# A change to a kernel

A Trainium2 kernel in raw Bass. Each change is traced through the code before it is run; then its result is given, and at the end why.

## The inputs

From the reference program:

~~~python
kernel_name = 'mk_xattn_ffn_d2_seqx_r4_6cc0a0'
~~~

The reference program's inputs, by name, type and shape:

~~~text
x: float32 [4, 512, 256]
ctx_768: float32 [4, 1024, 192]
L0_xattn_w_q: float32 [256, 1024]
L0_xattn_w_k: float32 [192, 1024]
L0_xattn_w_v: float32 [192, 1024]
L0_xattn_w_o: float32 [1024, 256]
L0_xattn_b_o: float32 [256]
L0_ffn_gate_weight: float32 [32, 256]
L0_ffn_e_score_correction_bias: float32 [32]
L0_ffn_experts_gate_up: float32 [32, 256, 256]
L0_ffn_experts_down: float32 [32, 256, 128]
L0_ffn_shared_gate_w: float32 [256, 256]
L0_ffn_shared_up_w: float32 [256, 256]
L0_ffn_shared_down_w: float32 [256, 256]
L1_xattn_Wq: float32 [256, 1024]
L1_xattn_Wk: float32 [192, 1024]
L1_xattn_Wv: float32 [192, 1024]
L1_xattn_Wo: float32 [1024, 256]
L1_xattn_bo: float32 [256]
L1_ffn_up: float32 [8, 512, 256]
L1_ffn_gate: float32 [8, 512, 256]
L1_ffn_down: float32 [8, 256, 512]
L1_ffn_router: float32 [8, 256]
L1_ffn_w_up_s: float32 [512, 256]
L1_ffn_w_gate_s: float32 [512, 256]
L1_ffn_w_down_s: float32 [256, 512]
~~~

## The kernel

This version passes the check below. Parts that the changes do not touch are left out, as marked.

~~~python
import concourse.bass as bass
from concourse import mybir
from contextlib import ExitStack
F32 = mybir.dt.float32
F32R = mybir.dt.float32r
I32 = mybir.dt.int32
ALU = mybir.AluOpType
ACT = mybir.ActivationFunctionType
AX = mybir.AxisListType
ds = bass.ds
P = 128
BATCH, SEQ, DIM = 4, 512, 256
SKV, CTXD = 1024, 192
HEADS, DH = 16, 64
TOK = BATCH * SEQ
NT = TOK // P
KD = DIM // P
HP = HEADS // 2
QT = SEQ // P
KVT = SKV // P
WCOL = (KD + 2) * P + DIM
VCOL = 4 * P
MCOL = 2 * KD * P + DIM
BANK = 512
BLK = TOK // BANK
# ... lines 26 to 31 left out
SORTED = LAYERS[1]
TILES = NT + SORTED["experts"] - 1
# ... lines 34 to 36 left out
ECOL = GATE_UP + SORTED["per"] * DIM
WIDE = DIM + 1
def build(nc, x, ctx_top, ctx_bot, layer_in, out):
# ... lines 40 to 42 left out
    with stack:
        def sb(where, name, shape, dt=F32):
            return where.enter_context(nc.sbuf_tensor(name, shape, dt))
        def sems(where, prefix, names):
            return {n: where.enter_context(nc.semaphore(f"{prefix}_{n}")) for n in names.split()}
        ident = sb(stack, "ident", [P, P])
        ones = sb(stack, "ones", [P, DH])
        xnT_hi = sb(stack, "xnT_hi", [P, KD, TOK], F32R)
        xnT_lo = sb(stack, "xnT_lo", [P, KD, TOK], F32R)
        xres = sb(stack, "xres", [P, NT, DIM])
        ctx_stage = sb(stack, "ctx_stage", [P, SKV])
        ctx_scope = stack.enter_context(scope())
        ctx_hi = sb(ctx_scope, "ctx_hi", [P, 2, SKV], F32R)
        ctx_lo = sb(ctx_scope, "ctx_lo", [P, 2, SKV], F32R)
        ctx_hl = sb(ctx_scope, "ctx_hl", [P, 2, SKV], F32R)
        first_chunk = ctx_stage[:, 0:MCOL]
        sorted_rows = ctx_stage[:, 0:2 * WIDE].rearrange("p (t d) -> p t d", d=WIDE)
        rt_stage = ctx_stage[:, MCOL:MCOL + KD * LAYERS[0]["experts"]]
# ... lines 61 to 70 stand in the diff
                                          "mt mrow mdma qk exp acc total inv pv norm ohi olo out added staged chi clo "
                                          "raw1 raw2 pad stat link var sqrt scale xn xn_even tr xhi xlo kept acc1")
        def attention_phase(tag, weights, value_weights, bias, xres, prefetch, source=None, again=False, keep=False, clear=()):
            with scope() as s:
                raw = sb(s, tag + "raw", [P, WCOL])
                raw_v = sb(s, tag + "raw_v", [P, VCOL])
                w_split = sb(s, tag + "w_split", [P, 2, 2, WCOL], F32R)
                wv = sb(s, tag + "wv", [P, 2, VCOL], F32R)
                k_st = sb(s, tag + "k_st", [P, 2, 2, SKV], F32R)
                k_hs = sb(s, tag + "k_hs", [P, 2, 2, SKV], F32R)
                q_hh = sb(s, tag + "q_hh", [P, 2, 2, SEQ], F32R)
                q_lm = sb(s, tag + "q_lm", [P, 2, 2, SEQ], F32R)
                v = sb(s, tag + "v", [P, 2, KVT, 2 * P])
                probs = sb(s, tag + "probs", [P, 2, KVT, SEQ])
                psums = sb(s, tag + "psums", [P, 2, SEQ])
                row_max = sb(s, tag + "row_max", [P, QT, 32 + 1])
                inv = sb(s, tag + "inv", [P, SEQ])
                o_split = sb(s, tag + "o_split", [P, 2, SEQ], F32R)
                bias_sb = sb(s, tag + "bias_sb", [P, DIM])
# ... lines 90 to 92 left out
                xn = sb(s, tag + "xn", [P, 2, DIM])
                sem = attention_sems | sems(s, tag, "x0 x1 id top bot chi0 clo0 clo1" if source is not None else "")
                flat = probs[:, :, :, :].rearrange("p h n q -> p (h n q)")
                bottom = flat[:, 4 * BANK:6 * BANK]
                xn_first = flat[:, 6 * BANK:8 * BANK].rearrange("p (t d) -> p t d", d=DIM)
                raw_of = {1: flat[:, 14 * BANK:14 * BANK + WCOL], 2: flat[:, 12 * BANK:12 * BANK + WCOL]}
                with nc.Block() as block:
                    O = bank(4)
                    SEGMENTS = BATCH * HP
# ... lines 102 to 105 left out
                    LAST = slice((QT - 1) * P, SEQ)
# ... lines 107 to 126 left out
                    def batches_of(b):
                        return [(c, n * QT) for n, c in enumerate((b + 1, b - 1)) if 0 <= c < BATCH and (n == 0 or c < BATCH - 1)]
                    GROUPS = {}
                    for b in range(BATCH):
                        for place, (c, column) in enumerate(batches_of(b)):
                            for half in range(2):
                                GROUPS[b * HP + 5 + 2 * place + half] = (2 * c + half, column + 2 * half)
# ... lines 134 to 153 left out
                    def prepares(i):
                        return i // HP * 2 + i % HP if i % HP < 2 and (i // HP < BATCH - 1 or again) else None
                    @block.sync
                    def _(sp):
# ... lines 158 to 174 left out
                        def load_weights(n):
                            if n > 2:
                                sp.wait_ge(sem["wlo"], n if n > 3 else 1)
                            sp.dma_start(raw_weights(n), weights[n % HP, :, :]).then_inc(sem[f"raw{n}" if n in raw_of else "raw"], 16)
# ... lines 179 to 188 left out
                        def segment(i):
                            keep_rows(i)
                            n = prepares(i)
                            if n is not None:
                                nb = (i // HP + 1) % BATCH
# ... lines 194 to 212 left out
                            if i + 2 == SEGMENTS:
                                sp.wait_ge(sem["clo"], 2 * (BATCH if again else BATCH - 1))
                                prefetch(sp)
                        if source is not None:
                            sp.dma_start(xres[:, 0:QT, :], source[:, 0:QT, :]).then_inc(sem["x0"], 16)
# ... lines 218 to 225 left out
                        if source is not None:
                            sp.dma_start(xres[:, QT:NT, :], source[:, QT:NT, :]).then_inc(sem["x1"], 16)
# ... lines 228 to 240 left out
                    def _(pool):
# ... lines 242 to 253 left out
                        def segment(i):
                            n = 0
                            heads = range(2 if i + 1 < SEGMENTS else 1)
                            for kv in range(1, KVT):
                                for h in heads:
# ... lines 259 to 262 left out
                                    nc.gpsimd.tensor_tensor(psums[:, h, :], a, probs[:, h, kv, :], ALU.add).then_inc(sem["acc"], 1)
# ... lines 264 to 267 left out
                            if n is not None:
                                part, hi, lo = ((slice(0, P), ctx_hi, ctx_lo), (slice(DH, P), ctx_hl, ctx_hl))[n % 2]
# ... lines 270 to 274 left out
                                nc.gpsimd.tensor_tensor(lo[part, par, :], ctx_stage[part, :], hi[part, par, :], ALU.subtract)\
# ... lines 276 to 297 left out
                                nc.gpsimd.memset(k_hs[DH:DH + 1, par, h, :].bitcast(F32), -1.0).then_inc(sem["one"], 1)
                        pool.wait_ge(sem["one"], 4)
# ... lines 300 to 304 left out
                    def _(act):
# ... lines 306 to 343 left out
                        def normalise(to, b, g, t, n):
                            act.wait_ge(sem["scale"], b + 2)
                            nc.scalar.activation(to, xres[:, 2 * g + t, :], ACT.Identity, bias=shift[:, n:n + 1], scale=rstd[:, n:n + 1])\
# ... lines 347 to 356 left out
                        def high_rows(n, g, place):
                            act.wait_ge(sem["tr"], n + 1)
                            nc.scalar.activation(xnT_hi[:, :, group_columns(g)], group_bank(place), ACT.Copy).then_inc(sem["xhi"], 1)
# ... lines 360 to 421 left out
                    def _(dve):
# ... lines 423 to 445 left out
                        def maximum(i, qt):
# ... lines 447 to 449 left out
                            nc.vector.reduce_max(row_max[:, qt, 0:33:32],
                                                 psum[:, 0:4 * BANK].rearrange("p (h k) -> p h k", h=2), axis=AX.X).then_inc(sem["max"], 1)
# ... lines 452 to 465 left out
                        def last_sums(kvs):
                            for kv in kvs:
# ... lines 468 to 471 left out
                                nc.vector.tensor_tensor(psums[:, 1, :], a, probs[:, 1, kv, :], ALU.add).then_inc(sem["acc1"], 1)
# ... lines 473 to 486 left out
                        def add_output(i):
                            for half in range(2):
                                t = i // HP * QT + 2 * half
                                rows = xres[:, t:t + 2, :].rearrange("p t d -> p (t d)")
# ... lines 491 to 494 left out
                                nc.vector.tensor_tensor(rows, bank_of_output(i, half), rows, ALU.add).then_inc(sem["added"], 1)
                        def statistics(b, step):
# ... lines 497 to 499 left out
                            for t in range(QT):
                                nc.vector.bn_stats(stats[:, column + t, :], xres[:, c * QT + t, :]).then_inc(sem["stat"], 1)
# ... lines 502 to 506 left out
                        def variance(b):
                            c = columns_of(b)
                            me, se, mo, so = (stats[:, c, i] for i in (1, 2, 4, 5))
                            nc.vector.tensor_tensor(total_of[:, c], me, mo, ALU.add).then_inc(sem["link"], 1)
                            nc.vector.tensor_tensor(var[:, c], se, so, ALU.add).then_inc(sem["link"], 1)
                            link(b, 3, nc.vector.tensor_tensor(dif[:, c], me, mo, ALU.subtract))
                            link(b, 4, nc.vector.scalar_tensor_tensor(dif[:, c], dif[:, c], DIM / 4.0, dif[:, c], ALU.mult, ALU.mult))
                            link(b, 5, nc.vector.tensor_tensor(var[:, c], var[:, c], dif[:, c], ALU.add))
                            nc.vector.tensor_scalar(var[:, c], var[:, c], 1.0 / DIM, EPS, ALU.mult, ALU.add).then_inc(sem["var"], 1)
# ... lines 516 to 523 left out
                        def outer_scales(b):
                            c = columns_of(b)
                            link(b, 9, nc.vector.tensor_scalar(dif[:, c], dif[:, c], -0.5, 1.5, ALU.mult, ALU.add))
# ... lines 527 to 529 left out
                        def low_rows(n, g, place):
                            dve.wait_ge(sem["xhi"], n + 1)
                            cols = group_columns(g)
                            nc.vector.tensor_tensor(xnT_lo[:, :, cols], group_bank(place), xnT_hi[:, :, cols], ALU.subtract)\
                                .then_inc(sem["xlo"], 1)
# ... lines 535 to 537 left out
                        def low_context(n):
                            dve.wait_ge(sem["chi0"], n + 1)
                            part, stage, hi, lo = ((slice(0, P), ctx_stage[:, :], ctx_hi, ctx_lo), (slice(DH, P), bottom, ctx_hl, ctx_hl))[n]
                            nc.vector.tensor_tensor(lo[part, 0, half_of(0)], stage[part, half_of(0)], hi[part, 0, half_of(0)], ALU.subtract)\
                                .then_inc(sem["clo0"], 1)
                        def add_bias(b):
# ... lines 544 to 548 left out
                            rows = xres[:, b * QT:(b + 1) * QT, :]
                            nc.vector.tensor_tensor(rows, rows, bias_sb[:, :].unsqueeze(1).broadcast_to([P, QT, DIM]), ALU.add)\
# ... lines 551 to 597 left out
                        for g in range(2):
                            nc.vector.tensor_scalar(xn_first[:, 2 * g, :], xres[:, 2 * g, :], rstd[:, 2 * g:2 * g + 1],
                                                    shift[:, 2 * g:2 * g + 1], ALU.mult, ALU.add).then_inc(sem["xn_even"], 1)
# ... lines 601 to 626 left out
                    def _(pe):
# ... lines 628 to 657 left out
                        def queries(i):
# ... lines 659 to 663 left out
                            if i % HP == 0:
                                pe.wait_ge(sem["xlo"], 2 if i == 0 else number(i - 2) + 1)
                            rows, par = slice(i // HP * SEQ, (i // HP + 1) * SEQ), (i + 1) % 2
# ... lines 667 to 763 left out
                        def output(i, half):
                            n = i + 3
                            if half == 0:
                                if i + 1 in GROUPS:
                                    pe.wait_ge(sem["xlo"], number(i + 1) + 1)
# ... lines 769 to 777 left out
                            for t in range(2):
                                rows = slice((2 * half + t) * P, (2 * half + t + 1) * P)
# ... lines 780 to 841 left out
                        pe.wait_ge(sem["one"], 4)
# ... lines 843 to 848 left out
        expert_sems = sems(stack, "e", "rt pad ready rhi rlo logits copied turned scores step bias const picked counted taken placed "
# ... lines 850 to 857 left out
        def expert_phase(tag, cfg, bias, packed, xres, dispatch=None, prefetch=(None, None), wipe=None, clear=(), ahead=None):
            E, per, G = cfg["experts"], cfg["per"], cfg["groups"]
            chunks = cfg["shared"] + (E * per if dispatch is None else 0)
            with scope() as s:
# ... lines 862 to 872 left out
                xn = sb(s, tag + "xn", [P, NT - TAIL, DIM]) if dispatch is None else dispatch[0][:, TAIL:NT, 0:DIM]
# ... lines 874 to 877 left out
                late = sb(s, tag + "late", [P, TILES * SORTED["experts"]])
# ... lines 879 to 884 left out
                if dispatch is not None:
                    rows, slot_of, expert_of = dispatch
                    index, slots, tile_expert = (sb(s, tag + n, [P, n_]) for n, n_ in
                                                 (("index", TILES), ("slots", NT), ("tile_expert", TILES)))
# ... lines 889 to 898 left out
                sent = [s.enter_context(nc.semaphore(f"{tag}sent{n}")) for n in range(NT)] if dispatch else []
# ... lines 900 to 903 left out
                with nc.Block() as block:
# ... lines 905 to 932 left out
                    def _(sp):
# ... lines 934 to 936 left out
                        if dispatch is not None:
                            sp.dma_start(rows[:, 0:TAIL, 0:DIM], normal[0:TAIL * P, :].rearrange("(t p) d -> p t d", p=P)).then_inc(sem["kept"], 16)
# ... lines 939 to 958 left out
                    def _(pool):
                        pool.sem_inc(sem["wlo"], 2)
                        for part in (rt_hi, rt_lo):
                            nc.gpsimd.memset(part.bitcast(F32), 0.0).then_inc(sem["pad"], 1)
                        if dispatch is not None:
                            nc.gpsimd.iota(rows[:, :, DIM], pattern=[[P, NT]], base=0, channel_multiplier=1,
                                           allow_small_or_imprecise_dtypes=True).then_inc(sem["token"], 1)
# ... lines 966 to 971 left out
                        if wipe is not None:
                            nc.gpsimd.memset(zeros[:, 0:DIM], 0.0).then_inc(sem["zero"], 1)
                            nc.gpsimd.iota(zeros[:, DIM:WIDE], pattern=[[0, 1]], base=TOK, channel_multiplier=1,
# ... lines 975 to 981 left out
                        for u in HELPED:
                            if u % BLK == 2 and u > BLK and u < SHARED_UNITS:
                                low_weights(*divmod(u // BLK + 1, 2))
                            pool.wait_ge(sem["hhi"], u + 1)
                            nc.gpsimd.tensor_tensor(hid_lo[:, u % 4, :], hid[:, u % 2, :], hid_hi[:, u % 4, :], ALU.subtract)\
                                .then_inc(sem["hlo"], 1)
# ... lines 988 to 992 left out
                        if dispatch is not None:
                            pool.wait_ge(sem["placed"], 1)
                            pool.wait_ge(sem["kept"], 16)
                            pool.wait_ge(sem["token"], 1)
                            for t in range(NT):
                                nc.gpsimd.indirect_dma_start(sorted_x, bass.IndirectOffsetOnAxis(ap=slot_of[:, t:t + 1], axis=0),
                                                             rows[:, t, :], None).then_inc(sent[t], 16)
# ... lines 1000 to 1003 left out
                    def _(act):
# ... lines 1005 to 1007 left out
                        def unit(j, u):
                            k = j * ROUND
                            if u % BLK == 2 and not (isinstance(j, int) and (j, u) in ((0, 2), (ROUNDS - 1, ROUND - 2))):
                                c = u // BLK + 1
                                act.wait_ge(sem["down"], k + BLK * c)
                                split(j, c)
                            act.wait_ge(sem["gu"], k + (u + 1))
                            act.wait_ge(sem["mul"], k + (u + 1))
                            nc.scalar.activation(act_g[:, u % 2, :], bank(u % 2), ACT.Silu).then_inc(sem["silu"], 1)
                            act.wait_ge(sem["mul"], k + (u + 3))
                            act.wait_ge(sem["down"], k + (u + 1))
                            nc.scalar.activation(hid_hi[:, u % 4, :], hid[:, u % 2, :], ACT.Copy).then_inc(sem["hhi"], 1)
# ... lines 1020 to 1022 left out
                        def normalise(g):
                            n = 2 * g + 1
                            act.wait_ge(sem["scale"], 1)
                            nc.scalar.activation(xn[:, n, :], xres[:, TAIL + n, :], ACT.Identity, bias=shift[:, n:n + 1],
                                                 scale=rstd[:, n:n + 1]).then_inc(sem["xn_odd"], 1)
                        def high_rows(g):
                            act.wait_ge(sem["tr"], g + 1)
                            nc.scalar.activation(xnT_hi[:, :, group_columns(g)], group_bank(g), ACT.Copy).then_inc(sem["xhi"], 1)
# ... lines 1031 to 1062 left out
                        if ahead is not None:
                            act.wait_ge(sem["placed"], 1)
                            act.wait_ge(sem["gu"], UNITS)
                            ahead[1](act)
                    @block.vector
                    def _(dve):
                        dve.sem_inc(sem["mul"], 2)
                        dve.sem_inc(sem["fma"], 4)
                        def add(j, u):
                            k = j * ROUND
                            dve.wait_ge(sem["down"], k + (u + 5))
                            dve.wait_ge(sem["fma"], k + (u + 1))
                            for n in range(TB):
                                t = (u % BLK) * TB + n
                                acc = xres[:, t, :]
                                last = nc.vector.scalar_tensor_tensor(
                                    acc, bank(4 + 2 * (u % 2) + n // 2)[:, (n % 2) * DIM:(n % 2 + 1) * DIM],
                                    weights_of[:, ds(j * (2 * NT) + ((u // BLK) * NT + t), 1)], acc, ALU.mult, ALU.add)
                            last.then_inc(sem["fma"], 1)
                        def unit(j, u):
                            k = j * ROUND
                            number = k + u if isinstance(j, int) else None
                            dve.wait_ge(sem["silu"], k + (u + 1))
                            if number is not None and number - 2 in HELPED:
                                dve.wait_ge(sem["hlo"], number - 1)
                            nc.vector.tensor_tensor(hid[:, u % 2, :], bank(2 + u % 2), act_g[:, u % 2, :], ALU.mult)\
                                .then_inc(sem["mul"], 1)
                            if number in STEPS:
                                next(choosing, None)
                            if u >= 2:
                                add(j, u - 2)
                            if number in HELPED:
                                return
                            if number == HELPED.stop:
                                dve.wait_ge(sem["hlo"], HELPED.stop)
                            dve.wait_ge(sem["hhi"], k + (u + 1))
                            nc.vector.tensor_tensor(hid_lo[:, u % 4, :], hid[:, u % 2, :], hid_hi[:, u % 4, :], ALU.subtract)\
                                .then_inc(sem["hlo"], 1)
# ... lines 1101 to 1110 left out
                        def pick(v, k, n, eq, gt, sel, start):
# ... lines 1112 to 1120 left out
                            link(nc.vector.reduce_sum(need[:, :], gt[:, :, :], axis=AX.X))
                            link(nc.vector.tensor_scalar(need[:, :], need[:, :], -1.0, float(k), ALU.mult, ALU.add))
                            yield
                            link(nc.vector.tensor_tensor_scan(flat(sel[:, :, :]), flat(start[:, :, :]), flat(eq[:, :, :]), 0.0,
                                                              ALU.mult, ALU.add))
                            link(nc.vector.tensor_tensor(sel[:, :, :], sel[:, :, :], wide(need[:, :], n), ALU.is_le))
                            link(nc.vector.tensor_tensor(eq[:, :, :], eq[:, :, :], sel[:, :, :], ALU.mult))
                            link(nc.vector.tensor_tensor(sel[:, :, :], gt[:, :, :], eq[:, :, :], ALU.add))
                        def sort_tokens():
# ... lines 1130 to 1132 left out
                            link(nc.vector.tensor_tensor_scan(tile_expert[:, :], index[:, :], index[:, :], 0.0, ALU.mult, ALU.add))
                            link(nc.vector.tensor_scalar(index[:, :], tile_expert[:, :], -1.0, None, ALU.add))
# ... lines 1135 to 1138 left out
                            link(nc.vector.tensor_tensor_scan(upto[:, :, :].rearrange("p e t -> p (e t)"),
                                                              over[:, :, :].rearrange("p e t -> p (e t)"),
                                                              held[:, :, :].rearrange("p e t -> p (e t)"), 0.0, ALU.mult, ALU.add))
# ... lines 1142 to 1144 left out
                            link(nc.vector.reduce_sum(tiles[:, :], over[:, :, :], axis=AX.X))
                            link(nc.vector.memset(need[:, 0:E], 1.0))
                            link(nc.vector.tensor_tensor_scan(end[:, :], need[:, 0:E], tiles[:, :], 0.0, ALU.mult, ALU.add))
                            yield
                            link(nc.vector.tensor_tensor(past[:, :, :], end[:, :].unsqueeze(1).broadcast_to([P, TILES, E]),
                                                         index[:, :].unsqueeze(2).broadcast_to([P, TILES, E]), ALU.is_le))
                            link(nc.vector.reduce_sum(tile_expert[:, :], past[:, :, :], axis=AX.X))
                            link(nc.vector.tensor_scalar(expert_of[:, :], tile_expert[:, :], E - 1.0, None, ALU.min))
# ... lines 1153 to 1156 left out
                            link(nc.vector.tensor_tensor(upto[:, :, :], upto[:, :, :],
                                                         tiles[:, :].unsqueeze(2).broadcast_to([P, E, NT]), ALU.add))
                            link(nc.vector.tensor_tensor(gt[:, :, :], gt[:, :, :],
                                                         upto[:, :, :].rearrange("p e t -> p t e"), ALU.add))
                            link(nc.vector.tensor_tensor(gt[:, :, :], gt[:, :, :], sel[:, :, :], ALU.mult))
                            link(nc.vector.reduce_sum(slots[:, :], gt[:, :, :], axis=AX.X))
                            nc.vector.tensor_copy(slot_of[:, :], slots[:, :]).then_inc(sem["placed"], 1)
                        def choose():
                            dve.wait_ge(sem["scores"], 1)
                            if G:
                                dve.wait_ge(sem["bias"], 16)
                                link(nc.vector.tensor_tensor(choice[:, :, :], scores[:, :, :],
                                                             bias_sb[:, :].unsqueeze(1).broadcast_to([P, NT, E]), ALU.add))
                                link(nc.vector.reduce_max(flat(gmax[:, :, :]), flat(choice[:, :, :])
                                                          .rearrange("p (g m) -> p g m", m=E // G), axis=AX.X))
# ... lines 1172 to 1180 left out
                                link(nc.vector.reduce_sum(need[:, :], sel[:, :, :], axis=AX.X))
                                yield
                                link(nc.vector.tensor_scalar(need[:, :], need[:, :], 1e-20, None, ALU.add))
# ... lines 1184 to 1202 left out
                        for n in range(NT - TAIL):
                            nc.vector.bn_stats(stats[:, n, :], xres[:, TAIL + n, :]).then_inc(sem["stat"], 1)
                        dve.wait_ge(sem["stat"], NT - TAIL)
                        me, se, mo, so = (stats[:, :, i] for i in (1, 2, 4, 5))
                        chain(nc.vector.tensor_tensor(total_of[:, :], me, mo, ALU.add))
                        chain(nc.vector.tensor_tensor(var[:, :], se, so, ALU.add))
                        chain(nc.vector.tensor_tensor(dif[:, :], me, mo, ALU.subtract))
                        chain(nc.vector.scalar_tensor_tensor(dif[:, :], dif[:, :], DIM / 4.0, dif[:, :], ALU.mult, ALU.mult))
                        chain(nc.vector.tensor_tensor(var[:, :], var[:, :], dif[:, :], ALU.add))
                        nc.vector.tensor_scalar(var[:, :], var[:, :], 1.0 / DIM, EPS, ALU.mult, ALU.add).then_inc(sem["var"], 1)
# ... lines 1213 to 1218 left out
                        chain(nc.vector.tensor_scalar(dif[:, :], dif[:, :], -0.5, 1.5, ALU.mult, ALU.add))
# ... lines 1220 to 1222 left out
                        for g in range(2):
                            n = 2 * g
                            nc.vector.tensor_scalar(xn[:, n, :], xres[:, TAIL + n, :], rstd[:, n:n + 1], shift[:, n:n + 1],
                                                    ALU.mult, ALU.add).then_inc(sem["xn_even"], 1)
                        for g in range(2):
                            dve.wait_ge(sem["xhi"], g + 1)
                            nc.vector.tensor_tensor(xnT_lo[:, :, group_columns(g)], group_bank(g), xnT_hi[:, :, group_columns(g)],
                                                    ALU.subtract).then_inc(sem["xlo"], 1)
# ... lines 1231 to 1237 left out
                        dve.wait_ge(sem["hlo"], HELPED.stop)
                        rest(dve, unit)
                        add(ROUNDS - 1, ROUND - 2)
                        add(ROUNDS - 1, ROUND - 1)
                    @block.tensor
                    def _(pe):
                        pe.sem_inc(sem["down"], 4)
                        def gate_up(j, u):
                            k, par = j * ROUND, (u // BLK) % 2
                            rows = slice((u % BLK) * BANK, (u % BLK + 1) * BANK)
                            if u % BLK == 0:
                                pe.wait_ge(sem["wlo"], j * 2 + (u // BLK + 3))
                            pe.wait_ge(sem["mul"], k + (u + 1))
                            for g in range(2):
                                n = 0
                                for kd in range(KD):
                                    w = slice((g * KD + kd) * P, (g * KD + kd + 1) * P)
                                    for a, m in ((w_hi, xnT_hi), (w_hi, xnT_lo), (w_lo, xnT_hi)):
                                        last = nc.tensor.matmul(bank(2 * g + u % 2), a[:, par, w], m[:, kd, rows],
                                                                start=n == 0, stop=n == 3 * KD - 1)
                                        n += 1
                            last.then_inc(sem["gu"], 1)
                        def down(j, u):
                            k, par = j * ROUND, (u // BLK) % 2
                            w = slice(2 * KD * P, MCOL)
                            pe.wait_ge(sem["hlo"], k + (u + 1))
                            pe.wait_ge(sem["fma"], k + (u + 3))
                            for n in range(TB):
                                dst = bank(4 + 2 * (u % 2) + n // 2)[:, (n % 2) * DIM:(n % 2 + 1) * DIM]
                                rows = slice(n * P, (n + 1) * P)
                                for m, (a, b) in enumerate(((hid_hi, w_hi), (hid_hi, w_lo), (hid_lo, w_hi))):
                                    last = nc.tensor.matmul(dst, a[:, u % 4, rows], b[:, par, w], start=m == 0, stop=m == 2)
                            last.then_inc(sem["down"], 1)
                        def unit(j, u):
                            gate_up(j, u)
                            if u >= 2:
                                down(j, u - 2)
                        def count():
                            pe.wait_ge(sem["const"], 2)
                            pe.wait_ge(sem["mul"], 2 + COUNTED)
# ... lines 1278 to 1280 left out
                            for part in (slice(0, DH), slice(DH, P)):
                                last = nc.tensor.matmul(bank(0)[part, NT * E:2 * NT * E], ones[:, :], picked, start=True, stop=True)
# ... lines 1283 to 1319 left out
                        pe.wait_ge(sem["xlo"], 2)
# ... lines 1321 to 1323 left out
                        down(0, 0)
                        pe.wait_ge(sem["scores"], 1)
                        down(0, 1)
                        unit(0, 4)
                        if dispatch is not None:
                            gate_up(0, COUNTED)
                            count()
                            down(0, COUNTED - 2)
                            pe.wait_ge(sem["taken"], 2)
                        first_round(pe, unit, COUNTED + (dispatch is not None))
# ... lines 1334 to 1343 stand in the diff
                token = sb(s, tag + "token", [P, TILES], I32)
                xsT_hi = sb(s, tag + "xsT_hi", [P, 2, KD * P], F32R)
                xsT_lo = sb(s, tag + "xsT_lo", [P, 2, KD * P], F32R)
                gated = sb(s, tag + "gated", [P, 2, HID])
                hid = sb(s, tag + "hid", [P, 2, HID])
                hidT_hi = sb(s, tag + "hidT_hi", [P, 2, HID], F32R)
                hidT_lo = sb(s, tag + "hidT_lo", [P, 2, HID], F32R)
                DOWN = per * DIM
                gu_hi, gu_lo = xnT_hi, xnT_lo
                down_hi = sb(s, tag + "down_hi", [P, 2, DOWN], F32R)
# ... lines 1354 to 1360 stand in the diff
                        return not isinstance(r, int) or 0 <= 2 * r + u < TILES
                    def final(r, u):
                        return isinstance(r, int) and 2 * r + u == TILES - 1
                    def run(eng, step):
                        for u in (-1, 0, 1, 2):
                            step(0, u)
                        with eng.Fori(0, LOOP) as r:
                            for u in (3, 4):
                                step(r, u)
                        for u in range(3, TILES + 3 - 2 * LOOP):
                            step(LOOP, u)
                    def expert(eng, r, u):
                        e = eng.value_load(expert_of[0:1, ds(r * 2 + u, 1)], min_val=0, max_val=SORTED["experts"] - 1)
                        return lambda cols: weights[:, ds(e, 1), cols].rearrange("p a c -> p (a c)")
                    DOWN_COLS = slice(GATE_UP, ECOL)
                    @block.sync
                    def _(sp):
                        def load(u):
# ... lines 1379 to 1397 stand in the diff
                            w = expert(nc.gpsimd, 0, u)
                            pool.wait_ge(sem["dhi"], u + 1)
                            nc.gpsimd.tensor_tensor(down_lo[:, u % 2, :], w(DOWN_COLS), down_hi[:, u % 2, :], ALU.subtract)\
                                .then_inc(sem["dlo"], 1)
# ... lines 1402 to 1414 stand in the diff
                                free(u - 3)
                            if u >= 2:
                                store_rows(u - 2)
                    @block.scalar
                    def _(act):
                        def step(r, u):
                            k = r * 2
                            if there(r, u + 1):
                                par = (u + 1) % 2
                                act.wait_ge(sem["xt"], k + (u + 4))
                                act.wait_ge(sem["gu"], k + (u + 2))
                                nc.scalar.activation(xsT_hi[:, par, :], bank(5, KD * P), ACT.Copy).then_inc(sem["xhi"], 1)
                                w = expert(nc.scalar, r, u + 1) if u >= 0 else None
                                for cols in GATE_UP_HALVES if u >= 0 else ():
                                    nc.scalar.activation(gu_hi[:, par, cols], w(cols), ACT.Copy).then_inc(sem["ghi"], 1)
                            if there(r, u):
                                act.wait_ge(sem["gu"], k + (u + 3))
                                act.wait_ge(sem["mul"], k + (u + 1))
                                nc.scalar.activation(gated[:, u % 2, :], bank(u % 2), ACT.Silu).then_inc(sem["silu"], 1)
                            if there(r, u - 1):
                                par = (u - 1) % 2
                                w = expert(nc.scalar, r, u - 1)
                                act.wait_ge(sem["down"], k + u)
                                nc.scalar.activation(down_hi[:, par, :], w(DOWN_COLS), ACT.Copy).then_inc(sem["dhi"], 1)
                                act.wait_ge(sem["ht"], k + (u + 2))
                                nc.scalar.activation(hidT_hi[:, par, :], bank(4), ACT.Copy).then_inc(sem["hhi"], 1)
                        run(act, step)
                    @block.vector
                    def _(dve):
                        dve.sem_inc(sem["mul"], 2)
                        dve.sem_inc(sem["ycopy"], 2)
                        dve.sem_inc(sem["hlo"], 1)
                        def step(r, u):
                            k = r * 2
                            if there(r, u + 1):
                                par = (u + 1) % 2
                                dve.wait_ge(sem["xhi"], k + (u + 2))
                                nc.vector.tensor_tensor(xsT_lo[:, par, :], bank(5, KD * P), xsT_hi[:, par, :], ALU.subtract)\
                                    .then_inc(sem["xlo"], 1)
                                nc.vector.tensor_copy(token[:, ds(r * 2 + (u + 1), 1)], xs[:, par, DIM:WIDE]).then_inc(sem["token"], 1)
                                w = expert(nc.vector, r, u + 1) if u >= 0 else None
                                for n, cols in enumerate(GATE_UP_HALVES if u >= 0 else ()):
                                    dve.wait_ge(sem["ghi"], r * 4 + (2 * u + 3 + n))
                                    nc.vector.tensor_tensor(gu_lo[:, par, cols], w(cols), gu_hi[:, par, cols], ALU.subtract)\
                                        .then_inc(sem["glo"], 1)
                            if there(r, u):
                                dve.wait_ge(sem["silu"], k + (u + 1))
                                dve.wait_ge(sem["ht"], k + (u + 1))
                                nc.vector.tensor_tensor(hid[:, u % 2, :], bank(2 + u % 2), gated[:, u % 2, :], ALU.mult)\
                                    .then_inc(sem["mul"], 1)
                            if final(r, u - 1):
                                w = expert(nc.vector, r, u - 1)
                                dve.wait_ge(sem["dhi"], TILES)
                                nc.vector.tensor_tensor(down_lo[:, (u - 1) % 2, :], w(DOWN_COLS), down_hi[:, (u - 1) % 2, :],
                                                        ALU.subtract).then_inc(sem["dlo_last"], 1)
                            if there(r, u - 1):
                                par = (u - 1) % 2
                                dve.wait_ge(sem["hhi"], k + u)
                                nc.vector.tensor_tensor(hidT_lo[:, par, :], bank(4), hidT_hi[:, par, :], ALU.subtract)\
                                    .then_inc(sem["hlo"], 1)
                            if there(r, u - 2):
                                dve.wait_ge(sem["down"], k + (u + 1))
# ... lines 1477 to 1485 stand in the diff
                            pe.sem_inc(sem[n], 2)
                        def step(r, u):
                            k = r * 2
                            if there(r, u + 1):
                                pe.wait_ge(sem[f"xs{(u + 1) % 2}"], r * 16 + 16 * ((u + 1) // 2 + 1))
                                if there(r, u):
                                    pe.wait_ge(sem["xlo"], k + (u + 1))
                                for kd in range(KD):
                                    cols = slice(kd * P, (kd + 1) * P)
                                    last = nc.tensor.transpose(bank(5)[:, cols], xs[:, (u + 1) % 2, cols], ident[:, :])
                                last.then_inc(sem["xt"], 1)
                            if there(r, u):
                                par = u % 2
                                pe.wait_ge(sem["xlo"], k + (u + 1))
                                pe.wait_ge(sem["glo"], r * 4 + (2 * u + 2))
                                pe.wait_ge(sem["mul"], k + (u + 1))
                                for g in range(2):
                                    n = 0
                                    for kd in range(KD):
                                        part = slice(kd * P, (kd + 1) * P)
                                        cols = slice((g * KD + kd) * HID, (g * KD + kd + 1) * HID)
                                        for a, w in ((xsT_hi, gu_hi), (xsT_hi, gu_lo), (xsT_lo, gu_hi)):
                                            last = nc.tensor.matmul(bank(2 * g + par), a[:, par, part], w[:, par, cols],
                                                                    start=n == 0, stop=n == 3 * KD - 1)
                                            n += 1
                                last.then_inc(sem["gu"], 1)
                            if there(r, u - 1):
                                pe.wait_ge(sem["mul"], k + (u + 2))
                                pe.wait_ge(sem["hlo"], k + u)
# ... lines 1515 to 1517 left out
                                last.then_inc(sem["ht"], 1)
                            if there(r, u - 2):
                                par = u % 2
                                pe.wait_ge(sem["hlo"], k + u)
                                if final(r, u - 2):
                                    pe.wait_ge(sem["dlo_last"], 1)
                                else:
                                    pe.wait_ge(sem["dlo"], k + (u - 1))
                                pe.wait_ge(sem["ycopy"], k + (u - 1))
                                n = 0
                                for c in range(per):
                                    part, cols = slice(c * P, (c + 1) * P), slice(c * DIM, (c + 1) * DIM)
                                    for a, w in ((hidT_hi, down_hi), (hidT_hi, down_lo), (hidT_lo, down_hi)):
                                        last = nc.tensor.matmul(bank(6 + par, DIM), a[:, par, part], w[:, par, cols],
                                                                start=n == 0, stop=n == 3 * per - 1)
                                        n += 1
                                last.then_inc(sem["down"], 1)
# ... lines 1535 to 1537 left out
        attention_phase("L0a_", w["attention"], w["values"], w["out_bias"], xres, first_loads(cfg, w["router"], w["experts"]),
                        source=x_tiles, again=True)
        expert_phase("L0e_", cfg, w["router_bias"], w["experts"], xres, wipe=sorted_x, clear=attention_sems.values())
        w = layer_in[1]
        cfg = LAYERS[1]
        attention_phase("L1a_", w["attention"], w["values"], w["out_bias"], xres, first_loads(cfg, w["router"], w["experts"]),
                        keep=True, clear=expert_sems.values())
        ctx_scope.close()
        with scope() as s:
            place = sb(s, "L1slot_of", [P, NT], I32), sb(s, "L1expert_of", [P, TILES], I32)
            rows = sb(s, "L1rows", [P, NT, WIDE])
            weights = sb(s, "L1weights", [P, cfg["experts"], ECOL])
            loaded = [s.enter_context(nc.semaphore(f"L1loaded{n}")) for n in range(2)]
            parts = slice(0, 4), slice(4, cfg["experts"])
# ... lines 1552 to 1558 stand in the diff
            def first_high(act):
                for part in loaded:
                    act.wait_ge(part, 16)
                e = act.value_load(place[1][0:1, 0:1], min_val=0, max_val=SORTED["experts"] - 1)
                for cols in GATE_UP_HALVES:
                    nc.scalar.activation(xnT_hi[:, 0, cols], weights[:, ds(e, 1), cols].rearrange("p a c -> p (a c)"), ACT.Copy)\
                        .then_inc(sorted_sems["ghi"], 1)
            def first_low(pool):
                e = pool.value_load(place[1][0:1, 0:1], min_val=0, max_val=SORTED["experts"] - 1)
                for n, cols in enumerate(GATE_UP_HALVES):
                    pool.wait_ge(sorted_sems["ghi"], n + 1)
# ... lines 1570 to 1576 stand in the diff
    from concourse.bass_utils import run_bass_kernel_spmd
    a = {k: np.asarray(v) for k, v in inputs.items()}
    def pairs(wq, wk, wo):
        out = []
        for n in range(HP):
            k, q, o = (slice(hp % HP * P, (hp % HP + 1) * P) for hp in (n, n - 1, n - 3))
            cols = [wq[d * P:(d + 1) * P, q] for d in range(KD)]
            cols += [wk[:P, k], np.concatenate([wk[P:, k], wk[P:, k]], axis=0), wo[o]]
            out.append(np.concatenate(cols, axis=1))
        return np.ascontiguousarray(np.stack(out))
    def values(w):
        out = []
        for n in range(HP // 2):
            c = slice(n * 2 * P, (n + 1) * 2 * P)
            out.append(np.concatenate([w[:P, c], np.concatenate([w[P:, c], w[P:, c]], axis=0)], axis=1))
        return np.ascontiguousarray(np.stack(out))
    def chunk(gate, up, down):
        cols = [m[:, k * P:(k + 1) * P].T for m in (gate, up) for k in range(KD)]
        return np.concatenate(cols + [down.T], axis=1)
    def router(w):
        return np.ascontiguousarray(w.T.reshape(KD, P, w.shape[0]).transpose(1, 0, 2))
# ... lines 1598 to 1600 left out
    packed0 += [chunk(gu[:H], gu[H:], dn) for gu, dn in zip(a["L0_ffn_experts_gate_up"], a["L0_ffn_experts_down"])]
    packed1 = [chunk(a["L1_ffn_w_gate_s"][c * H:(c + 1) * H], a["L1_ffn_w_up_s"][c * H:(c + 1) * H],
                     a["L1_ffn_w_down_s"][:, c * H:(c + 1) * H]) for c in range(LAYERS[1]["shared"])]
    def sorted_expert(gate, up, down):
        cols = [m[:, k * P:(k + 1) * P].T for m in (gate, up) for k in range(KD)]
        return np.concatenate(cols + [down[:, c * P:(c + 1) * P].T for c in range(HID // P)], axis=1)
    ctxT = a["ctx_768"].reshape(BATCH * SKV, CTXD).T
    arrays = {
        "x": np.ascontiguousarray(a["x"].reshape(TOK, DIM)),
        "ctx_top": np.ascontiguousarray(ctxT[:P]),
        "ctx_bot": np.ascontiguousarray(np.concatenate([ctxT[P:], ctxT[P:]], axis=0)),
        "attention0": pairs(a["L0_xattn_w_q"], a["L0_xattn_w_k"], a["L0_xattn_w_o"]), "values0": values(a["L0_xattn_w_v"]),
        "out_bias0": np.ascontiguousarray(a["L0_xattn_b_o"]),
        "router0": router(a["L0_ffn_gate_weight"]), "router_bias0": np.ascontiguousarray(a["L0_ffn_e_score_correction_bias"]),
        "experts0": np.ascontiguousarray(np.stack(packed0)),
        "attention1": pairs(a["L1_xattn_Wq"], a["L1_xattn_Wk"], a["L1_xattn_Wo"]), "values1": values(a["L1_xattn_Wv"]),
        "out_bias1": np.ascontiguousarray(a["L1_xattn_bo"]),
        "router1": router(a["L1_ffn_router"]),
        "sorted1": np.ascontiguousarray(np.stack([sorted_expert(g, u, d) for g, u, d in
                                                  zip(a["L1_ffn_gate"], a["L1_ffn_up"], a["L1_ffn_down"])])),
        "experts1": np.ascontiguousarray(np.stack(packed1)),
# ... lines 1622 to 1629 stand in the diff
~~~

## The check

Each version is built for the chip and then run in the instruction-level simulator with its race detector on. The run must end, and the outputs must be finite and agree with the reference within bounds. A version can fail by a data race, a semaphore race, a deadlock, NaN or inf, wrong values, a read of memory that it has not written, or a refusal by the build. The simulator fills memory that was never written with NaN and refuses most reads of bytes that still belong to an earlier tile.

## Change 1, to the kernel above

~~~diff
--- before.py
+++ after.py
@@ -61,10 +61,9 @@
         spare = ctx_stage[:, MCOL + KD * LAYERS[0]["experts"]:]
         normal = nc.dram_tensor("normal", (TOK, DIM), F32, kind="Internal").ap()
         sorted_x = nc.dram_tensor("sorted_x", (TILES * P, WIDE), F32, kind="Internal").ap()
-        expert_out = nc.dram_tensor("expert_out", (TOK + P, DIM), F32, kind="Internal").ap()
         psum = stack.enter_context(nc.psum_tensor("psum", [P, 8 * BANK], F32))
         x_tiles = x.rearrange("(t p) d -> p t d", p=P)
-        out_tiles = out.rearrange("(t p) d -> p t d", p=P)
+        out_tiles = out[0:TOK, :].rearrange("(t p) d -> p t d", p=P)
         def bank(n, width=BANK):
             return psum[:, n * BANK:n * BANK + width]
         attention_sems = sems(stack, "a", "raw rawv bias biased whi wlo whiv wlov one kproj qproj vproj hi first_hi qhi klo qlo dup0 dup1 vc score max "
@@ -1334,10 +1333,9 @@
                         other_rounds(pe, unit)
                         down(ROUNDS - 1, ROUND - 2)
                         down(ROUNDS - 1, ROUND - 1)
-        def sorted_phase(tag, sem, weights, loaded, expert_of, rows, xres, store):
+        def sorted_phase(tag, sem, weights, loaded, expert_of, xres, store, out_rows):
             per = HID // P
             assert 2 * KD * HID == TOK and KD == 2
-            expert_tiles = expert_out[0:TOK, :].rearrange("(t p) d -> p t d", p=P)
             x_slots = sorted_x.rearrange("(t p) d -> t p d", p=P)
             xs = sorted_rows
             with scope() as s:
@@ -1354,7 +1352,6 @@
                 down_lo = sb(s, tag + "down_lo", [P, 2, DOWN], F32R)
                 y = sb(s, tag + "y", [P, 2, DIM])
                 OUTS = 4
-                back = [s.enter_context(nc.semaphore(f"{tag}back{n}")) for n in range(OUTS)]
                 LOOP = (TILES - 4) // 2
                 with nc.Block() as block:
                     def there(r, u):
@@ -1379,19 +1376,17 @@
                             sp.wait_ge(sem["xt"], u + 1)
                             sp.wait_ge(sem["token"], u - 1)
                             sp.dma_start(xs[:, u % 2, :], x_slots[u, :, :]).then_inc(sem[f"xs{u % 2}"], 16)
-                        for u in range(2, TILES):
+                        load(2)
+                        n = NT // OUTS
+                        sp.dma_start(out_rows[TOK:TOK + P, :], xres[:, 0, :]).then_inc(sem["out"], 16)
+                        for part in range(OUTS):
+                            sp.dma_start(store[:, part * n:(part + 1) * n, :], xres[:, part * n:(part + 1) * n, :])\
+                                .then_inc(sem["out"], 16)
+                        for u in range(3, TILES):
                             load(u)
-                        n = NT // OUTS
+                        sp.wait_ge(sem["out"], 16 * (OUTS + 1))
                         for par in range(2):
                             sp.wait_ge(sem[f"y{par}"], 16 * ((TILES + 1 - par) // 2))
-                        for part in range(OUTS):
-                            sp.dma_start(rows[:, part * n:(part + 1) * n, 0:DIM], expert_tiles[:, part * n:(part + 1) * n, :])\
-                                .then_inc(back[part], 16)
-                        for part in range(OUTS):
-                            sp.wait_ge(sem["sum"], n * (part + 1))
-                            sp.dma_start(store[:, part * n:(part + 1) * n, :], xres[:, part * n:(part + 1) * n, :])\
-                                .then_inc(sem["out"], 16)
-                        sp.wait_ge(sem["out"], 16 * OUTS)
                     @block.gpsimd
                     def _(pool):
                         def low_down(u):
@@ -1402,13 +1397,15 @@
                         def store_rows(u):
                             pool.wait_ge(sem["token"], u + 1)
                             pool.wait_ge(sem["ycopy"], 2 + u + 1)
-                            nc.gpsimd.indirect_dma_start(expert_out, bass.IndirectOffsetOnAxis(ap=token[:, u:u + 1], axis=0),
-                                                         y[:, u % 2, :], None).then_inc(sem[f"y{u % 2}"], 16)
+                            nc.gpsimd.indirect_dma_start(out_rows, bass.IndirectOffsetOnAxis(ap=token[:, u:u + 1], axis=0),
+                                                         y[:, u % 2, :], None, compute_op=ALU.add).then_inc(sem[f"y{u % 2}"], 16)
                         def free(u):
                             pool.wait_ge(sem[f"y{u % 2}"], 16 * (u // 2 + 1))
                             pool.sem_inc(sem["yfree"], 1)
                         pool.sem_inc(sem["yfree"], 2)
                         for u in range(1, TILES + 2):
+                            if u == 2:
+                                pool.wait_ge(sem["out"], 16 * (OUTS + 1))
                             if u < TILES:
                                 low_down(u - 1)
                             if u >= 3:
@@ -1477,9 +1474,6 @@
                                 dve.wait_ge(sem["yfree"], k + (u - 1))
                                 nc.vector.tensor_copy(y[:, u % 2, :], bank(6 + u % 2, DIM)).then_inc(sem["ycopy"], 1)
                         run(dve, step)
-                        for t in range(NT):
-                            dve.wait_ge(back[t // (NT // OUTS)], 16)
-                            nc.vector.tensor_tensor(xres[:, t, :], xres[:, t, :], rows[:, t, 0:DIM], ALU.add).then_inc(sem["sum"], 1)
                     @block.tensor
                     def _(pe):
                         for n in ("xt", "gu", "ht", "down"):
@@ -1552,7 +1546,7 @@
             def load(n):
                 return lambda sp: sp.dma_start(weights[:, parts[n], :], w["sorted"][parts[n], :, :].rearrange("e p c -> p e c"))\
                     .then_inc(loaded[n], 16)
-            sorted_sems = sems(s, "L1s_", "xs0 xs1 xt xhi xlo ghi glo dhi dlo gu silu mul ht hhi hlo down dlo_last ycopy y0 y1 yfree token sum out")
+            sorted_sems = sems(s, "L1s_", "xs0 xs1 xt xhi xlo ghi glo dhi dlo gu silu mul ht hhi hlo down dlo_last ycopy y0 y1 yfree token out")
             def first_tiles(sp):
                 for u in range(2):
                     sp.dma_start(sorted_rows[:, u, :], sorted_x[u * P:(u + 1) * P, :]).then_inc(sorted_sems[f"xs{u}"], 16)
@@ -1570,7 +1564,7 @@
                     nc.gpsimd.tensor_tensor(xnT_lo[:, 0, cols], weights[:, ds(e, 1), cols].rearrange("p a c -> p (a c)"),
                                             xnT_hi[:, 0, cols], ALU.subtract).then_inc(sorted_sems["glo"], 1)
             expert_phase("L1e_", cfg, None, w["experts"], xres, (rows, *place), (load(0), load(1)), ahead=(first_tiles, first_high, first_low))
-            sorted_phase("L1s_", sorted_sems, weights, loaded, place[1], rows, xres, out_tiles)
+            sorted_phase("L1s_", sorted_sems, weights, loaded, place[1], xres, out_tiles, out)
 def kernel(**inputs):
     import numpy as np
     import concourse.bacc as bacc
@@ -1622,8 +1616,8 @@
     }
     nc = bacc.Bacc("TRN2", target_bir_lowering=False, num_devices=1)
     d = {n: nc.dram_tensor(f"in_{n}", v.shape, mybir.dt.from_np(v.dtype), kind="ExternalInput").ap() for n, v in arrays.items()}
-    out = nc.dram_tensor("out", (TOK, DIM), F32, kind="ExternalOutput").ap()
+    out = nc.dram_tensor("out", (TOK + P, DIM), F32, kind="ExternalOutput").ap()
     layers = [{n: d.get(f"{n}{i}") for n in ("attention", "values", "out_bias", "router", "router_bias", "experts", "sorted")} for i in range(2)]
     build(nc, d["x"], d["ctx_top"], d["ctx_bot"], layers, out)
     r = run_bass_kernel_spmd(nc, [{f"in_{n}": v for n, v in arrays.items()}], core_ids=[0])
-    return r.results[0]["out"].reshape(BATCH, SEQ, DIM)
+    return r.results[0]["out"][:TOK].reshape(BATCH, SEQ, DIM)
~~~

### Trace

1. The diff, hunk by hunk.
   - DRAM `expert_out` is dropped and `out_tiles` views `out[0:TOK, :]`.
   - `sorted_phase` loses `rows`, gains `out_rows`, and `expert_tiles` goes.
   - The four `back` semaphores go.
   - SP: after `load(2)`, five DMAs write `out` from `xres`, each adding 16 to `sem["out"]`. The read-back of `expert_out` and the `sum` waits go, and the final waits are reordered.
   - Pool: `store_rows` scatters into `out_rows` with `compute_op=ALU.add`, and a wait on `out` is added at `u == 2`.
   - DVE: the closing loop of 16 adds goes.
   - `sum` leaves the semaphore list, and the call passes `out`.
   - `kernel` makes `out` (TOK + P, DIM) and slices `[:TOK]`.

2. Shapes. TOK = 4*512 = 2048, P = 128, NT = 16, DIM = 256. `out` is (2176, 256). `out[0:TOK, :]` gives [128, 16, 256]. With OUTS = 4, n = 4, so parts cover tiles 0–3, 4–7, 8–11 and 12–15. `out_rows[2048:2176, :]` is [128, 256], equal to `xres[:, 0, :]`. All 2176 rows are written once before any add. The shapes agree.

3. Names. `OUTS` is set before the Block, so both SP and Pool see it. Printed uses of `rows` in `sorted_phase` were the SP read-back and the DVE loop, both removed; `sem["sum"]` and `back` likewise. Lines 1515 to 1517 and 1535 to 1537 are left out; nothing printed points to one of these names there. The `rows` tensor itself remains for `expert_phase`, as does the dispatch scatter's source.

4. Is the accumulating scatter a legal operation? The Trainium skill's DMA page ties accumulate during DMA to SWDGE, that is GpSimd, and this is `nc.gpsimd.indirect_dma_start`. Source `y` is fp32 SBUF, destination fp32 DRAM, with no cast. The same page names indirect scatter with accumulate-add as a form that exists. The keyword spelling `compute_op` is not confirmed by any printed line; the operation itself is supported.

5. Does one scatter name a destination twice? The DMA page warns that duplicates in one DMA lose addends. Real rows take their token from `iota(rows[:, :, DIM], pattern=[[P, NT]], ... channel_multiplier=1)`, value t*128 + p, distinct over all 2048. Each token has one slot: `reduce_sum(slots[:, :], gt[:, :, :], axis=AX.X)` yields one number per (p, t), and one scatter per t sends it. Padding rows carry `iota(zeros[:, DIM:WIDE], pattern=[[0, 1]], base=TOK, channel_multiplier=1`, value 2048 + p. The wipe DMA lines are left out; the P extra rows, TOK to TOK + P - 1, match the largest padding index 2175. If a tile's row p keeps partition p's value, indices are distinct within a tile. Padding rows fall outside the `[:TOK]` result in any case, so loss among them cannot alter the answer. Index 2175 is in bounds.

6. Do successive scatters overlap in time? The DMA page says an accumulate reads, later writes, and loses another write between. Pool loop by hand: u=1 does `low_down(0)`. u=2 waits `out`, then `low_down(1)`, `store_rows(0)`. u=3 does `low_down(2)`, `free(0)` waiting y0 >= 16, then `store_rows(1)`. u=4 does `free(1)` waiting y1 >= 16, then `store_rows(2)`. u=5 does `free(2)` waiting y0 >= 32. In general `free(u-3)` precedes `store_rows(u-2)`, so each scatter is issued only after its predecessor's full count. At u=TILES+1, `free(TILES-2)` comes first, then `store_rows(TILES-1)`. At most one scatter is in flight; padding rows shared between tiles are also safe.

7. Is the seed in `out` complete before the first add? Five DMAs share `sem["out"]`, 5*16 = 80. Pool waits `16 * (OUTS + 1)` = 80. The sharing hazard on the DMA page concerns thresholds short of the total; 80 can be met only when every increment has come. The first scatter follows that wait in Pool's order, at the same u=2. SP waits for the same 80 and nothing clears it in the phase. The count closes both the DRAM race and a semaphore race.

8. Can that new Pool wait close a cycle? SP needs `load(2)`: xt >= 3 and token >= 1. PE starts xt at 2 and its step u=-1 transposes tile 0 after xs0 >= 16, loaded ahead by `first_tiles`, giving 3. ACT waits xt >= 3 and gu >= 1 (seeded 2), then increments xhi; DVE waits xhi >= 1 and copies token 0. None of this needs Pool at u=2. Before it, `low_down(0)` needs dhi >= 1, from ACT step u=1, as before. SP then issues the five DMAs without waiting. `load(3)` onward waits on xt and token only, as printed. The store is late by at most some microseconds. No cycle.

9. Is `xres` final when SP reads it? Formerly the `sum` wait covered this; now no wait in the phase names the shared experts' adds. The last DVE writes are `add(ROUNDS - 1, ROUND - 1)`, inside `expert_phase`'s Block. `sorted_phase` opens a fresh scope and Block, and its tensors reuse SBUF of the closed scope, while ACT and PE write `xnT_hi` and banks without waits on the former phase. That needs the Block's end to order engines. In addition SP's `load(2)` waits token >= 1, a DVE instruction that is queued after those adds with several waits between; DVE is strict FIFO by the skill. In `sorted_phase` no printed line writes `xres` any more, so no writer races the five reads.

10. Values. Before: xres + y row. Now `out` = xres, then + y row in fp32, once per token. Same sum. Padding seeds from `xres[:, 0, :]` are finite, so no NaN from unwritten memory.

11. End. SP waits out >= 80, then y0 >= 16*((TILES+1)//2) and y1 >= 16*(TILES//2): tiles of each parity, so all scatters land before the Block ends. The DVE `run` ends after the last `ycopy`, nothing waits for `sum`.

12. Weighing. The riskiest access is the accumulate into `out`; `pool.wait_ge(sem["out"], 16 * (OUTS + 1))` and `free(u - 3)` before `store_rows(u - 2)` close it. The residual doubt is the Block boundary ordering for `xres`. The forecast is a pass.

Verdict before the run: it passes the check (chance of passing: 87 in 100).

### Result

The version passed the check.

## Why change 1 passed

A near version failed with a data race:

~~~text
RaceCondition: Single-core race (core 0)
READ(out) without proper synchronization with prior op WRITE(out) that updates L1s__y1 to 176, but this READ only waited on L1s__y1 >= 160. Both are SDMA packets (numbered per (queue, engine) ring, over the whole run, in the order their producers registered them): prior is packet #37 on SWDGE queue 0 (qPoolDynamic) engine 0; current is packet #38 on SWDGE queue 0 (qPoolDynamic) engine 0: same ring (engine 0), but no packet from #37 up to (not including) #38 carries DMB, and a bit on the later packet itself orders nothing before it. Remedy: DMB on the earlier packet (or one between them) if the [cut]
[cut]
~~~

From that version to this one:

~~~diff
--- before.py
+++ after.py
@@ -1409,5 +1409,5 @@
                             if u < TILES:
                                 low_down(u - 1)
-                            if 3 <= u <= TILES:
+                            if u >= 3:
                                 free(u - 3)
                             if u >= 2:
~~~

The change turns `store_rows` into an accumulate: `compute_op=ALU.add` makes each scatter read `out` and write it back. The DMA page says nothing holds the bytes in between, so another write landing there is lost. On one queue, a later DMA's read or write is not ordered after an earlier DMA's write, and the page's cure is to wait for the earlier one's semaphore. That page's rule and the message agree here.

The place most easily broken is the last trip. `if u >= 3:` runs `free(u - 3)` ahead of `store_rows(u - 2)`, and `free` waits for the full count of the previous scatter. So `pool.wait_ge(sem[f"y{u % 2}"], 16 * (u // 2 + 1))` keeps one scatter in flight.

The near version stops with `3 <= u <= TILES`. Its message gives y1 = 176, which is 16 * 11, the scatter of tile 21. With TILES = 23, implied by that number, `store_rows(22)` comes at u = 24, where `free(21)` is skipped. The last y1 wait was `free(19)`, 16 * 10 = 160, as the message says. The slot count does not stall: `yfree` reaches 2 + 21 = 23, which is what DVE needs for tile 22. Only the ordering is lost. Shared rows are likely padding rows alone, so harm to the result on a chip is doubtful; not run.

The trace in hindsight. The forecast was right. Step 6 decided it: it names the final trip, "At u=TILES+1, `free(TILES-2)` comes first, then `store_rows(TILES-1)`", which is exactly the pair in the near version's message. One detail of step 9 is wrong: between the last adds and the copy of token 0, the printed DVE code has one wait, on `xhi`, not several. Its conclusion does not depend on that. Steps 7 and 11 recount correctly: five DMAs give 80, and the last waits cover 12 and 11 scatters.

Step 4 left the `compute_op` spelling open; the pass settles that the build takes it. Step 5 rested on the left-out wipe DMA lines, and step 9 on the Block boundary ordering the engines. The simulator pass reports no race on either, and settles nothing about the chip.

To carry over. When a plain scatter becomes an accumulating one and the scatters can share destination rows, check that every trip, the last included, is ordered after the previous scatter's completion before issuing, as the wait for its full count does here. A wait that frees a buffer may also carry that order.
